# A change to a kernel

A Trainium2 kernel in raw Bass. Each change is traced through the code before it is run; then its result is given, and at the end why.

## The reference

~~~python
import numpy as np
import jax
import jax.numpy as jnp
def _softmax(x, axis=-1):
    return jax.nn.softmax(x, axis=axis)
def _gelu(x):
    return jax.nn.gelu(x, approximate=True)
def _silu(x):
    return jax.nn.silu(x)
def _sigmoid(x):
    return jax.nn.sigmoid(x)
def _layernorm(x, axis=-1, eps=1e-05):
    m = jnp.mean(x, axis=axis, keepdims=True)
    v = jnp.var(x, axis=axis, keepdims=True)
    return (x - m) / jnp.sqrt(v + eps)
def _scatter_add(tgt, idx, src, axis=0):
    return tgt.at[idx].add(src)
def _segment_sum(src, seg, n):
    return jax.ops.segment_sum(src, seg, n)
kernel_name = 'mk_adj_resnorm_d1_adj_r2_cd0312'
def setup_inputs(seed: int=0):
    np.random.seed(seed)
    _w = jnp.asarray
    def _rec_inputs():
        import jax
        import jax.numpy as jnp
        _gk = jax.random.key(seed)
        x = -0.000929 + 1 * jax.random.normal(jax.random.fold_in(_gk, 1), (2048, 256), jnp.float32)
        _a = jax.random.bernoulli(jax.random.fold_in(_gk, 2), 0.00390625, (2048, 2048))
        _af = _a.astype(jnp.float32)
        _af = _af * jax.random.uniform(jax.random.fold_in(_gk, 3), (2048, 2048), jnp.float32, 0.05, 5.22011)
        adj = _af
        return (x, adj)
    x, adj = _rec_inputs()
    def _L0_gnn_setup():
        import jax, jax.numpy as jnp
        import numpy as np
        N = 1024
        HID = 256
        H = 8
        key = jax.random.key(seed)
        ks = jax.random.split(key, 8)
        x = jax.random.normal(ks[0], (N, HID), dtype=jnp.float32)
        sp = jax.random.normal(ks[1], (N, N), dtype=jnp.float32)
        zero_mask = jax.random.uniform(ks[2], (N, N)) < 0.2
        spatial_encoding = jnp.where(zero_mask, 0.0, sp)
        edge_encoding = jax.random.normal(ks[3], (N, N), dtype=jnp.float32)
        s = 1.0 / np.sqrt(HID)
        Wq = jax.random.normal(ks[4], (HID, HID * H), dtype=jnp.float32) * s
        Wk = jax.random.normal(ks[5], (HID, HID * H), dtype=jnp.float32) * s
        Wv = jax.random.normal(ks[6], (HID, HID * H), dtype=jnp.float32) * s
        Wout = jax.random.normal(ks[7], (HID * H, HID), dtype=jnp.float32) * (1.0 / np.sqrt(HID * H))
        return {'x': x, 'spatial_encoding': spatial_encoding, 'edge_encoding': edge_encoding, 'Wq': Wq, 'Wk': Wk, 'Wv': Wv, 'Wout': Wout}
    _L0_gnn_all = _L0_gnn_setup()
    _L0_gnn_in = {k: v for k, v in _L0_gnn_all.items() if k in ('Wq', 'Wk', 'Wv', 'Wout')}
    del _L0_gnn_all
    return {'x': x, 'adj': adj, 'L0_gnn_Wq': _L0_gnn_in['Wq'], 'L0_gnn_Wk': _L0_gnn_in['Wk'], 'L0_gnn_Wv': _L0_gnn_in['Wv'], 'L0_gnn_Wout': _L0_gnn_in['Wout']}
def reference(x, adj, L0_gnn_Wq, L0_gnn_Wk, L0_gnn_Wv, L0_gnn_Wout):
    import jax
    import jax.numpy as jnp
    def _L0_gnn_ref(x, spatial_encoding, edge_encoding, Wq, Wk, Wv, Wout):
        import jax, jax.numpy as jnp
        import numpy as np
        N = 1024
        HID = 256
        H = 8
        n, d = x.shape
        h = Wq.shape[1] // d
        scale = d ** (-0.5)
        q = (x @ Wq).reshape(h, n, d)
        k = (x @ Wk).reshape(h, n, d)
        v = (x @ Wv).reshape(h, n, d)
        a = jnp.einsum('hnd,hmd->hnm', q, k) * scale
        a = a + spatial_encoding + edge_encoding
        mask = spatial_encoding == 0.0
        a = jnp.where(mask, -1000000.0, a)
        a = jax.nn.softmax(a, axis=-1)
        a = jnp.where(mask, 0.0, a)
        out = jnp.einsum('hnm,hmd->hnd', a, v)
        out = out.transpose(1, 0, 2).reshape(n, h * d)
        return out @ Wout
    x = _layernorm(x + _L0_gnn_ref(x, adj, adj, L0_gnn_Wq, L0_gnn_Wk, L0_gnn_Wv, L0_gnn_Wout), axis=-1)
    return x
_drawn_inputs = setup_inputs
def setup_inputs(seed=0):
    import zlib
    import numpy as np
    out = dict(_drawn_inputs(seed))
    spreads = {}
    factors = {}
    for name, (base, spread) in spreads.items():
        noise = np.random.default_rng([zlib.crc32(name.encode()), seed]).standard_normal(out[name].shape)
        drawn = base * np.exp(spread * noise) if base else spread * noise
        out[name] = jnp.asarray(drawn.astype(out[name].dtype))
    for name, factor in factors.items():
        out[name] = (out[name] * factor).astype(out[name].dtype)
    return out
~~~

## The kernel

This version passes the check below. Parts that the changes do not touch are left out, as marked.

~~~python
from contextlib import ExitStack
import concourse.bass as bass
from concourse import mybir
F32 = mybir.dt.float32
F32R = mybir.dt.float32r
U8 = mybir.dt.uint8
ALU = mybir.AluOpType
ACT = mybir.ActivationFunctionType
AX_X = mybir.AxisListType.X
P = 128
BANK = 512
HI, LO = 0, 1
BIG = 2.0 ** 100
FLOOR = -1.0e6
NO_FLOOR = -(2.0 ** 120)
LOWEST = -3.0e38
EPS = 1e-5
QUAD, QUADS = 32, 4
LAG = 3
RING = 6
SLOTS = 5
LO_EVERY = 2
def graph_attention_layernorm(nc, x, adj, wq, wk, wv, wout, out):
    N, D = x.shape
    H = wq.shape[1] // D
    C = N // (N // H)
    R = N // H
    KC = D // P
    HALVES = R // P
    TILES = C * HALVES
    BANKS = N // BANK
    TPB = BANK // P
    CHUNKS = N // P
    ALL = H * TILES
    SCALE = float(D) ** -0.5
    assert C == H and KC == 2 and HALVES == 2 and BANKS == 4 and BANK == KC * R and TILES == 16
    with ExitStack() as ctx:
        def sem(name):
            return ctx.enter_context(nc.semaphore(name))
        def sbuf(name, shape, dt=F32, where=ctx):
            return where.enter_context(nc.sbuf_tensor(name, shape, dt))
        m_dram = nc.dram_tensor("m_dram", [TILES, P, N], F32, kind="Internal").ap()
        y_acc = sbuf("y_acc", [P, TILES, D])
        ident = sbuf("ident", [P, P])
        k_split = sbuf("k_split", [P, 2, KC, N], F32R)
        v_split = sbuf("v_split", [P, CHUNKS, 2, D], F32R)
        q_split = [sbuf(f"q_split{i}", [P, 2, KC, R], F32R) for i in range(2)]
        vt_split = [sbuf(f"vt_split{i}", [P, 2, KC, R], F32R) for i in range(2)]
        before = ExitStack()
        raw_places = []
        for i in range(SLOTS + 1):
            sbuf(f"high_place{i}", [P, KC, D], where=before)
            raw_places.append(sbuf(f"raw_w{i}", [P, KC, D], where=before))
        sbuf("high_place_x", [P, HALVES, D], where=before)
        raw_x = sbuf("raw_x", [P, HALVES, D], where=before)
        raw_slot, raw_wout = raw_places[:SLOTS], raw_places[SLOTS]
        before.close()
        w_slot = [sbuf(f"w_slot{i}", [P, 2, KC, D], F32R) for i in range(SLOTS)]
        w_out = sbuf("w_out", [P, 2, KC, D], F32R)
        x_t = sbuf("x_t", [P, 2, KC, R], F32R)
        m_sb = [sbuf(f"m_sb{i}", [P, N]) for i in range(2)]
        t_p = sbuf("t_p", [P, N])
        blocks = [sbuf(f"blocks{i}", [P, N]) for i in range(2)]
        p_turned = sbuf("p_turned", [P, N])
        p_split = [sbuf(f"p_split{i}", [P, 2, N], F32R) for i in range(2)]
        ONE_PLACE = TILES - 2
        adj_place = [blocks[1][:, i * BANK:(i + 1) * BANK] for i in range(BANKS)]
        def turned_place(tau):
            return blocks[(tau - ONE_PLACE + 1) % 2 if tau >= ONE_PLACE else 0]
        def turned_before(tau):
            return tau - 1 if tau < ONE_PLACE else tau - 2 if tau > ONE_PLACE else None
        by_pool, by_dve = {}, {}
        for a in range(TILES * BANKS):
            t, q = divmod(a, BANKS)
            kind = by_pool if q in ((2,) if t == 0 else (1, 2, 3)) else by_dve
            kind[a] = len(kind) + 1
        def mark_before(a):
            earlier = [e for e in by_pool if e < a and e % BANKS % 2 == a % BANKS % 2]
            return max(earlier) if earlier else None
        zero_mark = [sbuf(f"zero_mark{i}", [P, BANK], U8) for i in range(3)]
        small = sbuf("small", [P, 180])
        taken = [0]
        def part_of_small(n):
            taken[0] += n
            return small[:, taken[0] - n:taken[0]]
        maxima = part_of_small(TILES * (BANKS + 1)).rearrange("p (t b) -> p t b", t=TILES)
        neg_max, row_sum, floor_exp, rdenom, count, no_mask = (part_of_small(TILES) for _ in range(6))
        chunk_count = part_of_small(BANKS)
        ln = sbuf("ln", [P, 144])
        bn = ln[:, 0:6]
        mean_var = ln[:, 8:8 + 2 * TILES].rearrange("p (t s) -> p t s", s=2)
        var_eps, std, rstd, newton, inv = (ln[:, 64 + i * TILES:64 + (i + 1) * TILES] for i in range(5))
        y_bank = [ctx.enter_context(nc.psum_tensor(f"y_bank{i}", [P, BANK], F32)) for i in range(2)]
        bank = [ctx.enter_context(nc.psum_tensor(f"bank{i}", [P, BANK], F32)) for i in range(RING)]
        ident_filled, ident_ready = sem("ident_filled"), sem("ident_ready")
        x_loaded = sem("x_loaded")
        w_loaded = [sem(f"w_loaded{i}") for i in range(SLOTS)]
        w_hi, w_lo = sem("w_hi"), sem("w_lo")
        wout_loaded, wout_hi, wout_lo = sem("wout_loaded"), sem("wout_hi"), sem("wout_lo")
        y_loaded = [sem(f"y_loaded{i}") for i in range(2)]
        projected, proj_hi = sem("projected"), sem("proj_hi")
        scores_done = sem("scores_done")
        emptied = [sem(f"emptied{i}") for i in range(RING)]
        max_ready, exp_done, floor_done = sem("max_ready"), sem("exp_done"), sem("floor_done")
        turned = sem("turned")
        shuffled = [sem(f"shuffled{i}") for i in range(QUADS)]
        p_hi, p_lo = sem("p_hi"), sem("p_lo")
        denom_ready, rdenom_ready = sem("denom_ready"), sem("rdenom_ready")
        y_done, y_half, y_added = sem("y_done"), sem("y_half"), sem("y_added")
        adj_loaded = [sem(f"adj_loaded{i}") for i in range(4)]
        marked, m_scaled, m_by_pool, m_by_dve = sem("marked"), sem("m_scaled"), sem("m_by_pool"), sem("m_by_dve")
        counted, floor_part, floors = sem("counted"), sem("floor_part"), sem("floors")
        m_stored = [sem(f"m_stored{i}") for i in range(2)]
        m_loaded = [sem(f"m_loaded{i}") for i in range(2)]
        bn_ready, mv_ready, ln_var, ln_std = sem("bn_ready"), sem("mv_ready"), sem("ln_var"), sem("ln_std")
        ln_step, normed, stored = sem("ln_step"), sem("normed"), sem("stored")
        adj_rows = adj.rearrange("(f p c) j -> c f p j", f=HALVES, c=C)
        x_pairs = x.rearrange("(f p c) e -> c p f e", f=HALVES, c=C)
        out_tokens = out.rearrange("(f p c) e -> f p c e", f=HALVES, c=C)
        y_tokens = y_acc[:].rearrange("p (c f) e -> p f c e", f=HALVES)
        TERMS = [(a, b, k) for k in range(KC) for a, b in ((HI, HI), (HI, LO), (LO, HI))]
        home, nth, fills = {}, {}, [0] * RING
        def give_home(key):
            r = len(home) % RING
            fills[r] += 1
            home[key] = (r, fills[r])
            if key[0] != "s":
                nth[key] = len(nth)
        w_order = {}
        def in_order(key):
            give_home(key)
            if key[0] in ("k", "q", "vt"):
                w_order[key] = len(w_order)
        LAST_Q = 2 * (C - 2)
        TURN_X = LAST_Q + 1
        FIRST_V = {(0, 3): (("vt", 0), ("vt", 1)), (1, 0): (("v", 0), ("vt", 2)), (1, 1): (("v", 1), ("vt", 3)),
                   (1, 2): (("v", 2), ("vt", 4)), (1, 3): (("v", 3), ("vt", 5)), (2, 0): (("v", 4), ("vt", 6)),
                   (2, 1): (("v", 5), ("vt", 7)), (2, 2): (("v", 6),), (2, 3): (("v", 7),)}
        LATER_V = {(1, 2): (("vt", 0),), (1, 3): (("vt", 1),), (2, 0): (("v", 0), ("vt", 2), ("v", 1), ("vt", 3)),
                   (2, 1): (("v", 2), ("vt", 4)), (2, 2): (("v", 3), ("vt", 5)), (2, 3): (("v", 4), ("vt", 6)),
                   (3, 0): (("v", 5), ("vt", 7)), (3, 1): (("v", 6), ("v", 7))}
        FIRST_K = {(0, 0): (4, 5), (0, 1): (6, 7)}
        NEXT_K = {(TILES - 1, 0): (0,), (TILES - 1, 1): (1, 2), (TILES - 1, 2): (3, 4), (TILES - 1, 3): (5, 6)}
        def due(tau, b):
            h, t = divmod(tau, TILES)
            if h >= H:
                return
            for c in FIRST_K.get((t, b), ()) if h == 0 else ((C - 1,) if (t, b) == (0, 0) else ()):
                yield "k", h, c
            if t % 2 == 0 and t <= LAST_Q and b == (2 if tau == 0 else 1):
                yield "q", h, t // 2 + 1
            for kind, c in (LATER_V if h else FIRST_V).get((t, b), ()):
                yield kind, h, c
            if h + 1 < H:
                if (t, b) == (TURN_X, 3):
# ... lines 156 to 160 left out
        def keys_due(tau):
            return tau % TILES == TILES - 1 and tau < ALL - 1
        START = (("k", 0, 0), ("k", 0, 1), ("q", 0, 0), ("k", 0, 2), ("k", 0, 3))
        in_order(("x", 0))
        for key in START:
            in_order(key)
        for tau in range(ALL):
# ... lines 168 to 172 left out
        W_FROM = {"k": wk, "q": wq, "vt": wv}
        LAST_TILES = ALL - 2
        EARLY_NORM = TILES - 4
        NORM_PARTS = [slice(0, EARLY_NORM), slice(EARLY_NORM, TILES - 2), slice(TILES - 2, TILES)]
        FIRST_NORM = slice(0, 3)
        def q_slot(h, c):
            return q_split[(h * C + c) % 2]
        def halves(bank_ap):
            return bank_ap[:].rearrange("p (o r) -> p o r", o=2)
        def place_of(key, part):
            kind, h = key[0], key[1]
            if kind == "x":
                return x_t[:, part]
            if kind == "k":
                return k_split[:, part, :, key[2] * R:(key[2] + 1) * R]
            if kind == "q":
                return q_slot(h, key[2])[:, part]
            if kind == "vt":
                return vt_split[key[2] % 2][:, part]
            return v_split[:, key[2] * HALVES:(key[2] + 1) * HALVES, part, :]
        def w_of(key):
            return w_slot[w_order[key] % SLOTS]
        def w_columns(n):
            kind, _, c = w_keys[n]
            return W_FROM[kind].rearrange("(k p) n -> p k n", p=P)[:, :, c * D:(c + 1) * D]
        def rows_of(w, h):
            return w[h * R:(h + 1) * R, :].rearrange("(a p) e -> p a e", p=P)
        def quad(i):
            return slice(i * QUAD, (i + 1) * QUAD)
        def m_piece(a):
            t, q = divmod(a, BANKS)
            rows = BANK // C
            return m_sb[t % 2][:].rearrange("p (c r) -> p c r", c=C)[:, :, q * rows:(q + 1) * rows]
        def moved_by_sync(tau):
            return QUADS - 1 if tau < ALL - 1 else QUADS // 2
        def by_chunk(ap):
            return ap.rearrange("p (j i b) -> p j i b", i=QUADS, b=QUAD)
        with nc.Block() as block:
            @block.sync
            def _(sp):
                def load_x(h):
                    if h:
                        sp.wait_ge(projected, nth["q", h - 1, C - 1] + 1)
                    sp.dma_start(raw_x[:], rows_of(x, h)).then_inc(x_loaded, 16)
                def load_w(n):
                    sp.dma_start(raw_slot[n % SLOTS][:], w_columns(n)).then_inc(w_loaded[n % SLOTS], 16)
                def load_wout(h):
                    if h:
                        sp.wait_ge(projected, nth["v", h - 1, C - 1] + 1)
                    sp.dma_start(raw_wout[:], rows_of(wout, h)).then_inc(wout_loaded, 16)
                def m_of(a):
                    if a in by_pool:
                        sp.wait_ge(m_by_pool, by_pool[a])
                    else:
                        sp.wait_ge(m_by_dve, by_dve[a])
                def load_adj(t, q):
                    if t >= TILES:
                        return
                    if t:
                        m_of((t - 1) * BANKS + q)
                    sp.dma_start(adj_place[q], adj_rows[t // 2, t % 2][:, q * BANK:(q + 1) * BANK]
                                 ).then_inc(adj_loaded[q], 16)
                def store_m(t):
                    for a in (t * BANKS, t * BANKS + 2, t * BANKS + 3):
                        m_of(a)
                    if t >= 2:
                        sp.wait_ge(m_stored[t % 2], 16 * (t // 2))
                    sp.dma_start(m_dram[t], m_sb[t % 2][:]).then_inc(m_stored[t % 2], 16)
                def load_y(c):
                    if c >= 2:
                        sp.wait_ge(y_loaded[c % 2], 16 * (c // 2))
                    sp.dma_start(y_acc[:, c * HALVES:(c + 1) * HALVES], x_pairs[c]).then_inc(y_loaded[c % 2], 16)
                def shuffle(tau, i):
                    if i == 0:
                        sp.wait_ge(turned, tau + 1)
                    if tau:
                        sp.wait_ge(p_lo, 4 * (tau - 1) + i + 1)
                    for j in range(moved_by_sync(tau)):
                        sp.dma_start(p_turned[quad(j), i * BANK:(i + 1) * BANK],
                                     turned_place(tau)[quad(i), j * BANK:(j + 1) * BANK]).then_inc(shuffled[i], 16)
                load_x(0)
                load_w(1)
# ... lines 255 to 281 left out
                def store_out(first, stop):
                    for f in range(HALVES):
                        sp.dma_start(out_tokens[f][:, first:stop], y_tokens[:, f, first:stop]).then_inc(stored, 16)
# ... lines 285 to 293 left out
            def _(pe):
                def own(key):
                    r, fill = home[key]
                    if fill > 1:
                        pe.wait_ge(emptied[r], fill - 1)
                    return bank[r]
                def wait_emptied(key):
                    r, fill = home[key]
                    pe.wait_ge(emptied[r], fill)
                def project(key, left, right):
                    dst = own(key)
                    for o in range(2):
                        for i, (a, b, k) in enumerate(TERMS):
                            mm = nc.tensor.matmul(dst[:, o * R:(o + 1) * R], left[:, a, k, o * P:(o + 1) * P],
                                                  right[:, b, k, :], start=(i == 0), stop=(i == len(TERMS) - 1))
                    mm.then_inc(projected, 1)
                def project_x(key):
                    wait_emptied(("x", key[1]))
                    pe.wait_ge(w_lo, w_order[key] + 1)
                    project(key, w_of(key), x_t)
                def project_v(key):
                    kind, h, c = key
                    pe.wait_ge(wout_lo, h + 1)
                    wait_emptied(("vt", h, c))
                    project(key, vt_split[c % 2], w_out)
                def turn_x(h):
                    dst = own(("x", h))
                    pe.wait_ge(x_loaded, 16 * (h + 1))
                    for kc in range(KC):
                        for f in range(HALVES):
                            mm = nc.tensor.transpose(dst[:, kc * R + f * P:kc * R + (f + 1) * P],
                                                     raw_x[:, f, kc * P:(kc + 1) * P], ident[:])
                    mm.then_inc(projected, 1)
                def scores(tau, b):
# ... lines 328 to 336 left out
                    for i, (a, kk, k) in enumerate(TERMS):
                        mm = nc.tensor.matmul(dst[:], q[:, a, k, f * P:(f + 1) * P],
                                              k_split[:, kk, k, b * BANK:(b + 1) * BANK],
                                              start=(i == 0), stop=(i == len(TERMS) - 1))
                    mm.then_inc(scores_done, 1)
                def values_hi(tau, g):
# ... lines 343 to 354 left out
                def values_lo(tau, first, last):
                    y = y_bank[tau % 2]
                    if first == 0:
                        pe.wait_ge(p_lo, 4 * (tau + 1))
                    for j in range(TPB * first, TPB * (last + 1)):
                        mm = nc.tensor.matmul(y[:, 0:D], p_split[tau % 2][:, LO, j * P:(j + 1) * P],
                                              v_split[:, j, HI], start=False, stop=(j == CHUNKS - 1))
                    if last == BANKS - 1:
                        mm.then_inc(y_done, 1)
                def values(tau, g):
                    values_hi(tau, g)
                    if tau % TILES == TILES - 1 and tau < ALL - 1:
                        values_lo(tau, g, g)
                    elif g % LO_EVERY == LO_EVERY - 1:
                        values_lo(tau, g + 1 - LO_EVERY, g)
# ... lines 370 to 373 left out
                for tau in range(ALL + LAG):
                    for g in range(BANKS):
# ... lines 376 to 379 left out
                        for key in due(tau, g):
                            if key[0] == "x":
                                turn_x(key[1])
                            elif key[0] == "v":
                                project_v(key)
                            else:
                                project_x(key)
                    if LAST_TILES <= tau < ALL:
                        for g in range(BANKS):
                            values(tau - LAG, g)
            @block.gpsimd
            def _(pool):
                nc.gpsimd.memset(t_p[:, 0:P], 1.0).then_inc(ident_filled, 1)
                pool.wait_ge(ident_filled, 1)
                nc.gpsimd.affine_select(out=ident[:], in_=t_p[:, 0:P], compare_op=ALU.is_equal, fill=0.0, base=0,
                                        pattern=[[-1, P]], channel_multiplier=1).then_inc(ident_ready, 1)
                split = [0]
                def lo_w(upto):
                    while split[0] < min(upto, len(w_keys)):
                        n = split[0]
                        split[0] = n + 1
                        w = w_slot[n % SLOTS]
                        pool.wait_ge(w_hi, n + 1)
                        nc.gpsimd.tensor_tensor(w[:, LO], raw_slot[n % SLOTS][:], w[:, HI].bitcast(F32),
                                                ALU.subtract).then_inc(w_lo, 1)
                def lo_wout(h):
                    pool.wait_ge(wout_hi, h + 1)
                    nc.gpsimd.tensor_tensor(w_out[:, LO], raw_wout[:], w_out[:, HI].bitcast(F32),
                                            ALU.subtract).then_inc(wout_lo, 1)
                def lo_p(tau, i):
                    hi, lo = (by_chunk(p_split[tau % 2][:, part])[:, :, i, :] for part in (HI, LO))
                    pool.wait_ge(p_hi, 4 * tau + i + 1)
                    nc.gpsimd.tensor_tensor(lo, p_turned[:, i * BANK:(i + 1) * BANK].rearrange(
                        "p (j b) -> p j b", b=QUAD), hi.bitcast(F32), ALU.subtract).then_inc(p_lo, 1)
                def add_adj(t, q):
                    a = t * BANKS + q
                    pool.wait_ge(m_scaled, by_pool[a])
                    nc.gpsimd.tensor_tensor(m_piece(a), m_piece(a), adj_place[q].rearrange("p (r c) -> p c r", c=C),
                                            ALU.add).then_inc(m_by_pool, 1)
                lo_w(3)
                for key in START:
                    lo_w(w_order[key] + 4)
                    if key == START[2]:
                        add_adj(0, 2)
                for tau in range(ALL + LAG):
                    t = tau % TILES
                    for b in range(BANKS):
                        if keys_due(tau) and b < 2:
                            for key in due(tau, b):
                                lo_w(w_order[key] + 3)
                        if 2 <= tau < ALL + 2 and b < 2:
                            lo_p(tau - 2, 2 * b)
                            if tau < ALL + 1:
                                lo_p(tau - 2, 2 * b + 1)
                        if tau + 1 < TILES and b:
                            add_adj(t + 1, b)
                        for key in due(tau, b):
                            if key in w_order:
                                lo_w(w_order[key] + 3)
                        if t == 0 and tau < ALL and b == (1 if tau == 0 else BANKS - 1):
                            lo_wout(tau // TILES)
            @block.scalar
            def _(act):
                split = [0]
                def hi_w(upto):
                    while split[0] < min(upto, len(w_keys)):
                        n = split[0]
                        split[0] = n + 1
                        w = w_slot[n % SLOTS]
                        act.wait_ge(w_loaded[n % SLOTS], 16 * (n // SLOTS + 1))
                        nc.scalar.activation(w[:, HI], raw_slot[n % SLOTS][:], ACT.Copy).then_inc(w_hi, 1)
                def load_w(n):
                    if n < len(w_keys):
                        if n >= SLOTS:
                            act.wait_ge(projected, nth[w_keys[n - SLOTS]] + 1)
                        act.dma_start(raw_slot[n % SLOTS][:], w_columns(n)).then_inc(w_loaded[n % SLOTS], 16)
                def hi_wout(h):
                    act.wait_ge(wout_loaded, 16 * (h + 1))
                    nc.scalar.activation(w_out[:, HI], raw_wout[:], ACT.Copy).then_inc(wout_hi, 1)
                def hi_of(key):
                    act.wait_ge(projected, nth[key] + 1)
                    nc.scalar.activation(place_of(key, HI), halves(bank[home[key][0]]), ACT.Copy,
                                         scale=SCALE / 2 if key[0] == "q" else 1.0).then_inc(proj_hi, 1)
                def exp_tile(tau):
                    t = tau % TILES
                    act.wait_ge(max_ready, tau + 1)
                    nc.scalar.activation(t_p[:], t_p[:], ACT.Exp, bias=neg_max[:, t:t + 1], scale=1.0,
                                         accum_out=row_sum[:, t:t + 1]).then_inc(exp_done, 1)
                    nc.scalar.activation(floor_exp[:, t:t + 1], maxima[:, t, BANKS:BANKS + 1], ACT.Exp,
                                         bias=neg_max[:, t:t + 1], scale=1.0).then_inc(floor_done, 1)
                def hi_p(tau, i):
                    if i == 0 and tau >= 2:
                        act.wait_ge(y_done, tau - 1)
                    act.wait_ge(shuffled[i], 64 * (tau + 1))
                    nc.scalar.activation(by_chunk(p_split[tau % 2][:, HI])[:, :, i, :],
                                         p_turned[:, i * BANK:(i + 1) * BANK].rearrange("p (j b) -> p j b", b=QUAD),
                                         ACT.Copy).then_inc(p_hi, 1)
                def sqrt_of(part, tiles):
                    act.wait_ge(ln_var, part + 1)
                    nc.scalar.activation(std[:, tiles], var_eps[:, tiles], ACT.Sqrt).then_inc(ln_std, 1)
                def load_m(tau):
                    if tau < TILES + 2:
                        act.wait_ge(m_stored[tau % 2], 16 * TILES // 2)
                    act.dma_start(m_sb[tau % 2][:], m_dram[tau % TILES]).then_inc(m_loaded[tau % 2], 16)
                def scale_mark(t, q):
                    a = t * BANKS + q
                    if t >= 2:
                        act.wait_ge(m_stored[t % 2], 16 * (t // 2))
                        act.wait_ge(max_ready, t - 1)
                    act.wait_ge(marked, a + 1)
                    nc.scalar.activation(m_piece(a), zero_mark[q % 2][:].rearrange("p (r c) -> p c r", c=C), ACT.Copy,
                                         scale=-BIG).then_inc(m_scaled, 1)
                def shuffle(tau, i):
                    if i == 0:
                        act.wait_ge(turned, tau + 1)
                    if tau:
                        act.wait_ge(p_lo, 4 * (tau - 1) + i + 1)
                    for j in range(moved_by_sync(tau), QUADS):
                        act.dma_start(p_turned[quad(j), i * BANK:(i + 1) * BANK],
                                      turned_place(tau)[quad(i), j * BANK:(j + 1) * BANK]).then_inc(shuffled[i], 16)
                def projected_of(tau, b):
                    for key in due(tau, b):
                        hi_of(key)
                        if key in w_order:
                            load_w(w_order[key] + SLOTS)
                            hi_w(w_order[key] + 3)
                load_w(0)
                hi_w(1)
                hi_of(("x", 0))
                hi_w(3)
                for key in START:
                    hi_of(key)
                    load_w(w_order[key] + SLOTS)
                    hi_w(w_order[key] + 4)
                    if key == START[2]:
                        scale_mark(0, 2)
                for tau in range(ALL + LAG):
                    h, t = divmod(tau, TILES)
                    if 1 <= tau <= ALL:
                        exp_tile(tau - 1)
                    if TILES <= tau + 1 < ALL:
                        load_m(tau + 1)
                    for b in range(BANKS):
                        if keys_due(tau) and b < 2:
                            projected_of(tau, b)
                        if 2 <= tau < ALL + 2 and b < 2:
                            hi_p(tau - 2, 2 * b)
                            hi_p(tau - 2, 2 * b + 1)
                        if tau + 1 < TILES and b:
                            scale_mark(t + 1, b)
                        if not (keys_due(tau) and b < 2):
                            projected_of(tau, b)
                        if tau == ALL and b == 1:
                            sqrt_of(0, NORM_PARTS[0])
                        if 1 <= tau <= ALL and b == 2:
                            for i in range(QUADS):
                                shuffle(tau - 1, i)
                        if t == 0 and tau < ALL and b == (1 if tau == 0 else BANKS - 1):
                            hi_wout(h)
                sqrt_of(1, NORM_PARTS[1])
                sqrt_of(2, NORM_PARTS[2])
            @block.vector
            def _(dve):
                def lo_of(key):
                    r = home[key][0]
                    dve.wait_ge(proj_hi, nth[key] + 1)
                    hi = place_of(key, HI).bitcast(F32)
                    if key[0] == "q":
                        nc.vector.scalar_tensor_tensor(out=place_of(key, LO), in0=halves(bank[r]), scalar=SCALE / 2,
                                                       in1=hi, op0=ALU.mult, op1=ALU.subtract
                                                       ).then_inc(emptied[r], 1)
                    else:
                        nc.vector.tensor_tensor(place_of(key, LO), halves(bank[r]), hi, ALU.subtract
                                                ).then_inc(emptied[r], 1)
                def score(tau, b):
                    r, t = home["s", tau, b][0], tau % TILES
                    dve.wait_ge(scores_done, BANKS * tau + b + 1)
                    if b == 0 and tau >= TILES:
                        dve.wait_ge(m_loaded[tau % 2], 16 * (tau // 2 - TILES // 2 + 1))
                    if b == 0 and tau:
                        dve.wait_ge(turned, tau)
                    if tau < TILES and b == 0:
                        dve.wait_ge(m_by_pool, max(n for a, n in by_pool.items() if a // BANKS == tau))
                        dve.wait_ge(m_by_dve, max(n for a, n in by_dve.items() if a // BANKS == tau))
                    nc.vector.tensor_tensor_reduce(out=t_p[:, b * BANK:(b + 1) * BANK], in0=bank[r][:],
                                                   in1=m_sb[tau % 2][:, b * BANK:(b + 1) * BANK], scale=2.0,
                                                   scalar=LOWEST, op0=ALU.add, op1=ALU.max,
                                                   accum_out=maxima[:, t, b:b + 1]).then_inc(emptied[r], 1)
                def row_max(tau):
                    t = tau % TILES
                    for b in range(BANKS):
                        r, fill = home["s", tau, b]
                        dve.wait_ge(emptied[r], fill)
                    if tau < TILES:
                        dve.wait_ge(floors, tau + 1)
                    nc.vector.tensor_reduce(neg_max[:, t:t + 1], maxima[:, t], AX_X, ALU.max,
                                            negate=True).then_inc(max_ready, 1)
                def turn(tau):
                    if tau and turned_before(tau) is not None:
                        for i in range(QUADS):
                            dve.wait_ge(shuffled[i], 64 * (turned_before(tau) + 1))
                    elif tau:
                        dve.wait_ge(m_by_pool, len(by_pool))
                        dve.wait_ge(m_by_dve, len(by_dve))
                    dve.wait_ge(exp_done, tau + 1)
                    nc.vector.transpose(turned_place(tau)[:].rearrange("p (q j b) -> p j q b", q=QUADS, b=QUAD),
                                        t_p[:].rearrange("p (j q b) -> p j q b", q=QUADS, b=QUAD)
                                        ).then_inc(turned, 1)
                def denominator(tau):
                    t = tau % TILES
                    dve.wait_ge(floor_done, tau + 1)
                    nc.vector.tensor_scalar(row_sum[:, t:t + 1], floor_exp[:, t:t + 1], count[:, t:t + 1],
                                            row_sum[:, t:t + 1], ALU.mult, ALU.add).then_inc(denom_ready, 1)
                    dve.wait_ge(denom_ready, tau + 1)
                    nc.vector.reciprocal(rdenom[:, t:t + 1], row_sum[:, t:t + 1]).then_inc(rdenom_ready, 1)
                def add_y(tau):
                    t = tau % TILES
                    y = y_acc[:, t, :]
                    if tau < TILES and t % HALVES == 0:
                        dve.wait_ge(y_loaded[t // HALVES % 2], 16 * (t // HALVES // 2 + 1))
                    dve.wait_ge(rdenom_ready, tau + 1)
                    dve.wait_ge(y_done, tau + 1)
                    nc.vector.scalar_tensor_tensor(out=y, in0=y_bank[tau % 2][:, 0:D], scalar=rdenom[:, t:t + 1], in1=y,
                                                   op0=ALU.mult, op1=ALU.add).then_inc(y_half, 1)
                    dve.wait_ge(y_half, tau + 1)
                    nc.vector.scalar_tensor_tensor(out=y, in0=y_bank[tau % 2][:, D:2 * D], scalar=rdenom[:, t:t + 1],
                                                   in1=y, op0=ALU.mult, op1=ALU.add).then_inc(y_added, 1)
                def build(t, q):
                    a = t * BANKS + q
                    mark = zero_mark[q % 2 if a in by_pool else 2]
                    dve.wait_ge(adj_loaded[q], 16 * (t + 1))
                    if t:
                        dve.wait_ge(counted, t)
                    if a in by_pool and mark_before(a) is not None:
                        dve.wait_ge(m_scaled, by_pool[mark_before(a)])
                    if a in by_dve and by_dve[a] > 1:
                        dve.wait_ge(m_by_dve, by_dve[a] - 1)
                    nc.vector.tensor_scalar(mark[:], adj_place[q], 0.0, None, ALU.is_equal, ALU.add,
                                            accum_out=chunk_count[:, q:q + 1]).then_inc(marked, 1)
                    if a in by_dve:
                        if t >= 2:
                            dve.wait_ge(m_stored[t % 2], 16 * (t // 2))
                        dve.wait_ge(marked, a + 1)
                        nc.vector.scalar_tensor_tensor(
                            out=m_piece(a), in0=mark[:].rearrange("p (r c) -> p c r", c=C), scalar=-BIG,
                            in1=adj_place[q].rearrange("p (r c) -> p c r", c=C),
                            op0=ALU.mult, op1=ALU.add).then_inc(m_by_dve, 1)
                    if q == BANKS - 1:
                        dve.wait_ge(marked, a + 1)
                        nc.vector.tensor_reduce(count[:, t:t + 1], chunk_count, AX_X, ALU.add).then_inc(counted, 1)
                        dve.wait_ge(counted, t + 1)
                        nc.vector.tensor_scalar(no_mask[:, t:t + 1], count[:, t:t + 1], 0.0, NO_FLOOR,
                                                ALU.is_equal, ALU.mult).then_inc(floor_part, 1)
                        dve.wait_ge(floor_part, t + 1)
                        nc.vector.tensor_scalar(maxima[:, t, BANKS:BANKS + 1], no_mask[:, t:t + 1], FLOOR, None,
                                                ALU.add).then_inc(floors, 1)
                def moments(t):
                    dve.wait_ge(y_added, (H - 1) * TILES + t + 1)
                    if t:
                        dve.wait_ge(mv_ready, t)
                    nc.vector.bn_stats(bn, y_acc[:, t, :]).then_inc(bn_ready, 1)
                    dve.wait_ge(bn_ready, t + 1)
                    nc.vector.bn_aggr(mean_var[:, t, :], bn).then_inc(mv_ready, 1)
                def all_vars(part, tiles):
                    dve.wait_ge(mv_ready, tiles.stop)
                    nc.vector.tensor_scalar(var_eps[:, tiles], mean_var[:, tiles, 1], EPS, None,
                                            ALU.add).then_inc(ln_var, 1)
                def inverse_std(part, tiles):
                    dve.wait_ge(ln_std, part + 1)
                    nc.vector.reciprocal(rstd[:, tiles], std[:, tiles]).then_inc(ln_step, 1)
                    dve.wait_ge(ln_step, 5 * part + 1)
                    nc.vector.tensor_tensor(newton[:, tiles], rstd[:, tiles], rstd[:, tiles],
                                            ALU.mult).then_inc(ln_step, 1)
                    dve.wait_ge(ln_step, 5 * part + 2)
                    nc.vector.tensor_tensor(inv[:, tiles], newton[:, tiles], var_eps[:, tiles],
                                            ALU.mult).then_inc(ln_step, 1)
                    dve.wait_ge(ln_step, 5 * part + 3)
                    nc.vector.tensor_scalar(newton[:, tiles], inv[:, tiles], -0.5, 1.5, ALU.mult,
                                            ALU.add).then_inc(ln_step, 1)
                    dve.wait_ge(ln_step, 5 * part + 4)
                    nc.vector.tensor_tensor(inv[:, tiles], newton[:, tiles], rstd[:, tiles],
                                            ALU.mult).then_inc(ln_step, 1)
                    dve.wait_ge(ln_step, 5 * part + 5)
                def normalise(tiles):
                    for t in range(tiles.start, tiles.stop):
                        nc.vector.tensor_scalar(y_acc[:, t, :], y_acc[:, t, :], mean_var[:, t, 0:1], inv[:, t:t + 1],
                                                ALU.subtract, ALU.mult).then_inc(normed, 1)
                def lo_p(tau, i):
                    hi, lo = (by_chunk(p_split[tau % 2][:, part])[:, :, i, :] for part in (HI, LO))
                    dve.wait_ge(p_hi, 4 * tau + i + 1)
                    nc.vector.tensor_tensor(lo, p_turned[:, i * BANK:(i + 1) * BANK].rearrange(
                        "p (j b) -> p j b", b=QUAD), hi.bitcast(F32), ALU.subtract).then_inc(p_lo, 1)
                lo_of(("x", 0))
                for q in range(BANKS):
# ... lines 674 to 715 left out
_INS = ["x", "adj", "L0_gnn_Wq", "L0_gnn_Wk", "L0_gnn_Wv", "L0_gnn_Wout"]
def kernel(**inputs):
# ... lines 718 to 722 left out
    for name in _INS:
        a = _np.ascontiguousarray(inputs[name])
        arrays[f"in_{name}_dram"] = a
        args.append(nc.dram_tensor(f"in_{name}_dram", a.shape, mybir.dt.from_np(a.dtype), kind="ExternalInput").ap())
    args.append(nc.dram_tensor("out_0_dram", inputs["x"].shape, F32, kind="ExternalOutput").ap())
# ... lines 728 to 731 left out
~~~

## The check

Each version is built for the chip and then run in the instruction-level simulator with its race detector on. The run must end, and the outputs must be finite and agree with the reference within bounds. A version can fail by a data race, a semaphore race, a deadlock, NaN or inf, wrong values, a read of memory that it has not written, or a refusal by the build. The simulator fills memory that was never written with NaN and refuses most reads of bytes that still belong to an earlier tile. The race detector takes semaphore waits and drains, with what follows from them, as order. Queue order serves between TensorE's matmuls and transposes, except in the row-tile case below; on another engine it does not order a compute instruction's write after an earlier compute instruction's read, whatever the distance. It also counts as data races, when nothing orders them, two engines on one PSUM bank and 32-partition quadrant, reads included; two matmuls from different row tiles of one tiling mode into one bank and quadrant; and two Pool instructions in which different Q7 cores both read or both write the same 16 partitions, the cores being counted from each operand's start partition. A wait on an engine's compute instruction covers its earlier compute instructions. Most reads of SBUF or PSUM bytes last written under another tensor's name are refused, padding included.

## Change 1, to the kernel above

~~~diff
--- before.py
+++ after.py
@@ -13,6 +13,7 @@
 BIG = 2.0 ** 100
 FLOOR = -1.0e6
 NO_FLOOR = -(2.0 ** 120)
+LEAST_NORMAL = 2.0 ** -126
 LOWEST = -3.0e38
 EPS = 1e-5
 QUAD, QUADS = 32, 4
@@ -69,16 +70,25 @@
             return blocks[(tau - ONE_PLACE + 1) % 2 if tau >= ONE_PLACE else 0]
         def turned_before(tau):
             return tau - 1 if tau < ONE_PLACE else tau - 2 if tau > ONE_PLACE else None
+        small = sbuf("small", [P, 180])
+        ACT_MARKS = (1, 2, 3)
+        big_count = small[:, 176:176 + len(ACT_MARKS)]
+        def marked_by_act(a):
+            return a // BANKS > 0 and a % BANKS in ACT_MARKS
         by_pool, by_dve = {}, {}
         for a in range(TILES * BANKS):
             t, q = divmod(a, BANKS)
             kind = by_pool if q in ((2,) if t == 0 else (1, 2, 3)) else by_dve
             kind[a] = len(kind) + 1
+        nth_mark, nth_absolute = {}, {}
+        for a in range(TILES * BANKS):
+            kind = nth_absolute if marked_by_act(a) else nth_mark
+            kind[a] = len(kind) + 1
         def mark_before(a):
-            earlier = [e for e in by_pool if e < a and e % BANKS % 2 == a % BANKS % 2]
+            earlier = [e for e in by_pool if e < a and not marked_by_act(e) and e % BANKS % 2 == a % BANKS % 2]
             return max(earlier) if earlier else None
         zero_mark = [sbuf(f"zero_mark{i}", [P, BANK], U8) for i in range(3)]
-        small = sbuf("small", [P, 180])
+        nonzero = sbuf("nonzero", [P, BANK], U8)
         taken = [0]
         def part_of_small(n):
             taken[0] += n
@@ -86,6 +96,7 @@
         maxima = part_of_small(TILES * (BANKS + 1)).rearrange("p (t b) -> p t b", t=TILES)
         neg_max, row_sum, floor_exp, rdenom, count, no_mask = (part_of_small(TILES) for _ in range(6))
         chunk_count = part_of_small(BANKS)
+        big = sbuf("big", [P, 1])
         ln = sbuf("ln", [P, 144])
         bn = ln[:, 0:6]
         mean_var = ln[:, 8:8 + 2 * TILES].rearrange("p (t s) -> p t s", s=2)
@@ -108,6 +119,8 @@
         denom_ready, rdenom_ready = sem("denom_ready"), sem("rdenom_ready")
         y_done, y_half, y_added = sem("y_done"), sem("y_half"), sem("y_added")
         adj_loaded = [sem(f"adj_loaded{i}") for i in range(4)]
+        big_filled = sem("big_filled")
+        absolute, unscaled = sem("absolute"), sem("unscaled")
         marked, m_scaled, m_by_pool, m_by_dve = sem("marked"), sem("m_scaled"), sem("m_by_pool"), sem("m_by_dve")
         counted, floor_part, floors = sem("counted"), sem("floor_part"), sem("floors")
         m_stored = [sem(f"m_stored{i}") for i in range(2)]
@@ -389,6 +402,7 @@
                             values(tau - LAG, g)
             @block.gpsimd
             def _(pool):
+                nc.gpsimd.memset(big[:], BIG).then_inc(big_filled, 1)
                 nc.gpsimd.memset(t_p[:, 0:P], 1.0).then_inc(ident_filled, 1)
                 pool.wait_ge(ident_filled, 1)
                 nc.gpsimd.affine_select(out=ident[:], in_=t_p[:, 0:P], compare_op=ALU.is_equal, fill=0.0, base=0,
@@ -414,8 +428,11 @@
                 def add_adj(t, q):
                     a = t * BANKS + q
                     pool.wait_ge(m_scaled, by_pool[a])
-                    nc.gpsimd.tensor_tensor(m_piece(a), m_piece(a), adj_place[q].rearrange("p (r c) -> p c r", c=C),
-                                            ALU.add).then_inc(m_by_pool, 1)
+                    adj_piece = adj_place[q].rearrange("p (r c) -> p c r", c=C)
+                    if marked_by_act(a):
+                        nc.gpsimd.tensor_tensor(m_piece(a), adj_piece, m_piece(a), ALU.subtract).then_inc(m_by_pool, 1)
+                    else:
+                        nc.gpsimd.tensor_tensor(m_piece(a), m_piece(a), adj_piece, ALU.add).then_inc(m_by_pool, 1)
                 lo_w(3)
                 for key in START:
                     lo_w(w_order[key] + 4)
@@ -486,9 +503,25 @@
                     if t >= 2:
                         act.wait_ge(m_stored[t % 2], 16 * (t // 2))
                         act.wait_ge(max_ready, t - 1)
-                    act.wait_ge(marked, a + 1)
+                    act.wait_ge(marked, nth_mark[a])
                     nc.scalar.activation(m_piece(a), zero_mark[q % 2][:].rearrange("p (r c) -> p c r", c=C), ACT.Copy,
                                          scale=-BIG).then_inc(m_scaled, 1)
+                def mark_zeros(t, q):
+                    a = t * BANKS + q
+                    if t >= 2:
+                        act.wait_ge(m_stored[t % 2], 16 * (t // 2))
+                        act.wait_ge(max_ready, t - 1)
+                    act.wait_ge(adj_loaded[q], 16 * (t + 1))
+                    if nth_absolute[a] > 1:
+                        act.wait_ge(m_scaled, by_pool[max(e for e in nth_absolute if e < a)])
+                        act.wait_ge(counted, t)
+                    nc.scalar.activation(nonzero[:], adj_place[q], ACT.Abs, scale=1.0 / LEAST_NORMAL
+                                         ).then_inc(absolute, 1)
+                    act.wait_ge(absolute, nth_absolute[a])
+                    nc.scalar.activation(m_piece(a), nonzero[:].rearrange("p (r c) -> p c r", c=C), ACT.Relu,
+                                         scale=-BIG, bias=big[:],
+                                         accum_out=big_count[:, ACT_MARKS.index(q):ACT_MARKS.index(q) + 1]
+                                         ).then_inc(m_scaled, 1)
                 def shuffle(tau, i):
                     if i == 0:
                         act.wait_ge(turned, tau + 1)
@@ -503,6 +536,7 @@
                         if key in w_order:
                             load_w(w_order[key] + SLOTS)
                             hi_w(w_order[key] + 3)
+                act.wait_ge(big_filled, 1)
                 load_w(0)
                 hi_w(1)
                 hi_of(("x", 0))
@@ -525,7 +559,10 @@
                         if 2 <= tau < ALL + 2 and b < 2:
                             hi_p(tau - 2, 2 * b)
                             hi_p(tau - 2, 2 * b + 1)
-                        if tau + 1 < TILES and b:
+                        if tau + 1 < TILES and b == 1:
+                            for q in ACT_MARKS:
+                                mark_zeros(t + 1, q)
+                        if tau + 1 < TILES and b and b not in ACT_MARKS:
                             scale_mark(t + 1, b)
                         if not (keys_due(tau) and b < 2):
                             projected_of(tau, b)
@@ -604,8 +641,28 @@
                     dve.wait_ge(y_half, tau + 1)
                     nc.vector.scalar_tensor_tensor(out=y, in0=y_bank[tau % 2][:, D:2 * D], scalar=rdenom[:, t:t + 1],
                                                    in1=y, op0=ALU.mult, op1=ALU.add).then_inc(y_added, 1)
+                def sum_counts(t):
+                    dve.wait_ge(marked, max(n for e, n in nth_mark.items() if e // BANKS == t))
+                    nc.vector.tensor_reduce(count[:, t:t + 1], chunk_count, AX_X, ALU.add).then_inc(counted, 1)
+                    dve.wait_ge(counted, t + 1)
+                    nc.vector.tensor_scalar(no_mask[:, t:t + 1], count[:, t:t + 1], 0.0, NO_FLOOR,
+                                            ALU.is_equal, ALU.mult).then_inc(floor_part, 1)
+                    dve.wait_ge(floor_part, t + 1)
+                    nc.vector.tensor_scalar(maxima[:, t, BANKS:BANKS + 1], no_mask[:, t:t + 1], FLOOR, None,
+                                            ALU.add).then_inc(floors, 1)
                 def build(t, q):
                     a = t * BANKS + q
+                    if marked_by_act(a):
+                        if q == max(ACT_MARKS):
+                            dve.wait_ge(m_scaled, by_pool[a])
+                            if t:
+                                dve.wait_ge(counted, t)
+                            nc.vector.tensor_scalar(chunk_count[:, ACT_MARKS[0]:ACT_MARKS[-1] + 1], big_count,
+                                                    1.0 / BIG, None, ALU.mult).then_inc(unscaled, 1)
+                            dve.wait_ge(unscaled, t)
+                        if q == BANKS - 1:
+                            sum_counts(t)
+                        return
                     mark = zero_mark[q % 2 if a in by_pool else 2]
                     dve.wait_ge(adj_loaded[q], 16 * (t + 1))
                     if t:
@@ -619,20 +676,13 @@
                     if a in by_dve:
                         if t >= 2:
                             dve.wait_ge(m_stored[t % 2], 16 * (t // 2))
-                        dve.wait_ge(marked, a + 1)
+                        dve.wait_ge(marked, nth_mark[a])
                         nc.vector.scalar_tensor_tensor(
                             out=m_piece(a), in0=mark[:].rearrange("p (r c) -> p c r", c=C), scalar=-BIG,
                             in1=adj_place[q].rearrange("p (r c) -> p c r", c=C),
                             op0=ALU.mult, op1=ALU.add).then_inc(m_by_dve, 1)
                     if q == BANKS - 1:
-                        dve.wait_ge(marked, a + 1)
-                        nc.vector.tensor_reduce(count[:, t:t + 1], chunk_count, AX_X, ALU.add).then_inc(counted, 1)
-                        dve.wait_ge(counted, t + 1)
-                        nc.vector.tensor_scalar(no_mask[:, t:t + 1], count[:, t:t + 1], 0.0, NO_FLOOR,
-                                                ALU.is_equal, ALU.mult).then_inc(floor_part, 1)
-                        dve.wait_ge(floor_part, t + 1)
-                        nc.vector.tensor_scalar(maxima[:, t, BANKS:BANKS + 1], no_mask[:, t:t + 1], FLOOR, None,
-                                                ALU.add).then_inc(floors, 1)
+                        sum_counts(t)
                 def moments(t):
                     dve.wait_ge(y_added, (H - 1) * TILES + t + 1)
                     if t:
~~~

### Trace

1. Hunks in diff order.
 - `LEAST_NORMAL` is new.
 - `small` moves up. `big_count = small[:, 176:179]`, `marked_by_act`, `nth_mark`, `nth_absolute` are new, and `mark_before` is narrowed.
 - `nonzero` (U8, 512 B) and `big` (4 B) are new SBUF tensors.
 - Semaphores `big_filled`, `absolute`, `unscaled` are new.
 - Pool: a memset of `big`; `add_adj` subtracts for ACT pieces.
 - ACT: `scale_mark` waits on `nth_mark`; `mark_zeros` is new; a wait on `big_filled`; three `mark_zeros` run at b == 1.
 - DVE: `sum_counts` is split out. `build` for q = 1, 2, 3 with t > 0 acts only at q = 3, where it rescales `big_count` into `chunk_count` and calls `sum_counts`.

2. Space, in bytes per partition. y_acc 16384, ident 512, k_split 32768, v_split 32768, q_split 8192, vt_split 8192, w_slot 20480, w_out 4096, x_t 4096, m_sb 16384, t_p 8192, blocks 16384, p_turned 8192, p_split 32768, zero_mark 1536, small 720, ln 576. The sum is 212240. Adding 512 and 4 gives 212756; with padding to 32 it is about 212800. The Trainium skill's SBUF page gives about 208 KiB usable, 212992. It fits. The raw/high places still lie under w_slot, w_out and x_t, since `small` is allocated after those.

3. Counts of `marked`. Tile 0 gives nth_mark 1, 2, 3, 4; each tile t ≥ 1 adds only q = 0, so nth_mark = 4 + t. `scale_mark(0, 2)` waits 3, as before. `sum_counts(0)` waits 4, `sum_counts(15)` waits 19. DVE issues 4 + 15 = 19 increments. Consistent. `unscaled` is incremented once per t ≥ 1 and waited as t: 1..15. Consistent.

4. Counts of `m_scaled`. by_pool: a=2 → 1, a=5,6,7 → 2,3,4, and so on to 46. ACT issues (0,2), then (1,1), (1,2), (1,3). `mark_zeros(1,2)` waits m_scaled ≥ 2, `(1,3)` waits 3, `(2,1)` waits 4. These protect `nonzero` against being overwritten while its Relu reads it. `absolute` waits 1, 2, 3, up to 45. That covers read-after-write on ACT itself.

5. Does ACT, now reading all three chunks at b == 1, wait in a cycle? At tau, t = tau+1: `m_stored` for tile t-2; `max_ready` ≥ t-1 = tau, already met by `exp_tile(tau-1)`; `adj_loaded[q]` ≥ 16(t+1), whose load waits on Pool's (tau, q), issued in Pool's trip tau-1 and needing ACT marks of trip tau-1; `counted` ≥ t, tile tau's count, needing `build(tau, 3)`, which needs the marks of trip tau-1. `hi_p(tau-2, ...)` precedes the marks, so Pool's `lo_p` is not held. Part of DVE's and SP's loop is left out (674 on, 255 to 281), so their exact positions are not seen. No cycle appears in the printed lines.

6. Arithmetic. Relu(BIG - BIG·u) is BIG for u = 0 and 0 for u ≥ 1; Pool computes adj - that, giving -BIG or adj. The matching old form was adj - BIG·mark, so values agree. But the first pass computes |adj|·2^126, and adj reaches 5.22: above 4 the product is at least 2^128, infinity in fp32, then converted to U8. If that saturates it is 255 and harmless; the Trainium skill does not say. This remains an open risk of E or F.

7. The bias `big`: Pool memset, then ACT's `act.wait_ge(big_filled, 1)` ahead of everything. Written before its first read. ACT's Relu with scale, pointer bias and accumulator is a legal form. The accumulator's sum is at most 512·2^100, finite.

8. Where does `big_count` lie? `part_of_small` hands out `maxima` 16·5 = 80 columns, then six of 16, 96 more, reaching 176, then `chunk_count = part_of_small(BANKS)`: columns 176:180. `big_count` is 176:179, by a hand-written slice. So `big_count[0]` is the same byte range as `chunk_count[:, 0:1]`; [1] and [2] are chunk_count 1 and 2.

9. Who writes column 176? On DVE, `build(t, 0)` with `accum_out=chunk_count[:, q:q + 1]`, for every t. On ACT, `mark_zeros(t, 1)` with `big_count[:, 0:1]`, for every t ≥ 1. Is there an order? Take t = 5. ACT waits: m_stored of tile 3, `max_ready` ≥ 4, `adj_loaded[1]` ≥ 96, `m_scaled` for (4,3), `counted` ≥ 5, `absolute`. `counted` ≥ 5 says tile 4's reduce is over; it says nothing of `build(5, 0)`. `adj_loaded[1]` follows Pool's (4,1), again before tile 5. On the DVE side `build(5, 0)` waits `adj_loaded[0]` ≥ 96, `counted` ≥ 5, `m_by_dve` for (4,0); none follows ACT's Relu of (5,1). The first wait in `build` that joins them is `dve.wait_ge(m_scaled, by_pool[a])` at q = 3, after `build(5,0)` has already been issued.

10. Could an indirect chain order them? ACT's earlier `hi_of` waits depend on banks emptied by DVE, and `due` and the DVE loop are partly left out. Such a chain would have to hold at every t from 1 to 15; the printed protocol for adjacency pieces has none, as no piece wait names `marked` ≥ 4 + t on ACT. At t = 1, q = 1 there is not even the `counted` wait.

11. Next pair: DVE's rescale reads 176:179 and writes 177:180, overlapping itself by one column, so its read values could be shifted in one instruction. Against ACT's next tile that write is closed by `counted` ≥ t+1.

12. Does the wrong count reach the output? `count` then contains either a 2^100-scale term or a small one. It multiplies `floor_exp`, exp(-1e6 - max) = 0 for ordinary rows, and the `is_equal 0.0` test sees nonzero either way. A fully masked row has y = 0. The output would likely stay right, so the collision shows as unordered writes instead of as values.

13. Weighing. Two engines write small column 176 with no wait between `build(t, 0)` and `mark_zeros(t, 1)`, on every tile from 1; this is met at tau = 0. The infinity in the U8 conversion is a possible but uncertain second. The forecast is a data race reported between ACT's accumulator output and DVE's.

Verdict before the run: it fails with a data race (chance of passing: 6 in 100).

### Result

The version produced NaN or inf.

~~~text
NonfiniteError: dt.float32@blocks1_set+512:[[2048, 128], [1, 512]]_scaled_and_biased has 73 nonfinite elements, 0.11138916015625%
~~~

## Trying a fix

Step 6 found this: `blocks1_set+512`, 512 wide, is `adj_place[1]`; its 73 nonfinite elements fit adjacencies of 4 or more times 2^126. Repair: a smaller scale and fp32 marks, avoiding dependence on U8 saturation. Steps 8 and 9 name a second fault: `big_count` needs its own columns.

~~~diff
--- before.py
+++ after.py
@@ -14,5 +14,5 @@
 FLOOR = -1.0e6
 NO_FLOOR = -(2.0 ** 120)
-LEAST_NORMAL = 2.0 ** -126
+LEAST_MARKED = 2.0 ** -20
 LOWEST = -3.0e38
 EPS = 1e-5
@@ -71,7 +71,7 @@
         def turned_before(tau):
             return tau - 1 if tau < ONE_PLACE else tau - 2 if tau > ONE_PLACE else None
-        small = sbuf("small", [P, 180])
+        small = sbuf("small", [P, 183])
         ACT_MARKS = (1, 2, 3)
-        big_count = small[:, 176:176 + len(ACT_MARKS)]
+        big_count = small[:, 180:180 + len(ACT_MARKS)]
         def marked_by_act(a):
             return a // BANKS > 0 and a % BANKS in ACT_MARKS
@@ -89,5 +89,4 @@
             return max(earlier) if earlier else None
         zero_mark = [sbuf(f"zero_mark{i}", [P, BANK], U8) for i in range(3)]
-        nonzero = sbuf("nonzero", [P, BANK], U8)
         taken = [0]
         def part_of_small(n):
@@ -516,8 +515,9 @@
                         act.wait_ge(m_scaled, by_pool[max(e for e in nth_absolute if e < a)])
                         act.wait_ge(counted, t)
-                    nc.scalar.activation(nonzero[:], adj_place[q], ACT.Abs, scale=1.0 / LEAST_NORMAL
+                    nc.scalar.activation(m_piece(a), adj_place[q].rearrange("p (r c) -> p c r", c=C), ACT.Abs,
+                                         scale=1.0 / LEAST_MARKED
                                          ).then_inc(absolute, 1)
                     act.wait_ge(absolute, nth_absolute[a])
-                    nc.scalar.activation(m_piece(a), nonzero[:].rearrange("p (r c) -> p c r", c=C), ACT.Relu,
+                    nc.scalar.activation(m_piece(a), m_piece(a), ACT.Relu,
                                          scale=-BIG, bias=big[:],
                                          accum_out=big_count[:, ACT_MARKS.index(q):ACT_MARKS.index(q) + 1]
~~~

The largest product is about 5.22 · 2^20, and times `BIG` it stays below 2^123; the smallest nonzero entry, 0.05, still gives far more than 1. `absolute` orders the in-place Relu. `small` grows by 12 bytes, within its padding, and `nonzero` frees 512. Columns 180 to 182 no longer meet `chunk_count`. Left-out loops may still hide a deadlock or race, but the printed waits cover the new accesses. Chance of passing: 82 in 100.

The patched version passed the check.

The run confirms the patched version in the simulator; it was not run on a chip. The patch cures the overflow and keeps the two ACT passes. It gives up detection down to 2^-126: a nonzero entry below 2^-20 would now be marked in part as a zero, though the drawn ones start at 0.05. The new columns of `big_count` remove the overlap with `chunk_count`, but no run tested that hunk alone.

## Why change 1 failed

The deciding rule is the check's own: NaN or inf fails the run, and the value is tested after scale and bias, before the function and before any narrow conversion. Until the change, DVE compared `adj` with 0.0 unscaled, and the large factor met only marks of 0 or 1.

For the shared column the rule is that two engines' writes to the same bytes need a wait between them. Before the change only DVE wrote `chunk_count`.

Whether a chip would be harmed by the infinity is unclear: it depends on how an infinity converts to U8.

The trace in hindsight. Step 6 found the cause, "infinity in fp32, then converted to U8", but let the verdict hang on whether the conversion saturates. The check fails on an infinity on the way, so the product itself decided the case. The printed range up to 5.22011 makes it practically certain.

Step 13 then ranked the faults wrongly. Inside `mark_zeros` the Abs is issued and awaited through `absolute` before the Relu writes `big_count[:, 0:1]`. The overflow, likely met at (1, 1), therefore comes before any ACT write to column 176.

The second fault of steps 8 to 10 stands in the printed code: no printed wait orders `build(t, 0)` against ACT's accumulator write. Most of the DVE loop is left out, so an order that follows from it is not excluded. Even with an order, the later write would overwrite the other's count in column 176. It was not run to a report. The patched version moves `big_count` to columns 180 to 182, which removes this overlap and that of step 11. Step 11 miscounts that one: a read of columns 176:179 and a write of 177:180 are offset by one column and share two, 177 and 178.

The space sum of step 2 and the counts of steps 3 and 4 recount correctly.

To carry over. When a change puts a large scale on an activation's input, multiply it by the input of largest magnitude, add the bias, and compare with the fp32 limit. Under this check an infinity before the function fails the run, whatever a later narrow conversion would do.
